# A change to a kernel

A Trainium2 kernel in Tile. Each change is traced through the code before it is run; then its result is given, and at the end why.

## The inputs

From the reference program:

~~~python
kernel_name = 'mk_cond_seq_d2_seqx_r2_6e005e'
~~~

The reference program's inputs, by name, type and shape:

~~~text
x: float32 [2, 2048, 512]
cond_1024: float32 [2, 512]
mask_BxSxSx11_ik0: int32 [2, 2048, 2048, 11]
L0_cond_Wq: float32 [512, 512]
L0_cond_bq: float32 [512]
L0_cond_Wk: float32 [512, 512]
L0_cond_bk: float32 [512]
L0_cond_Wv: float32 [512, 512]
L0_cond_bv: float32 [512]
L0_cond_Wo: float32 [512, 512]
L0_cond_bo: float32 [512]
L0_cond_Wln1: float32 [512, 1024]
L0_cond_bln1: float32 [1024]
L0_cond_Wln2: float32 [512, 1024]
L0_cond_bln2: float32 [1024]
L0_cond_W1: float32 [512, 2048]
L0_cond_b1: float32 [2048]
L0_cond_W2: float32 [2048, 512]
L0_cond_b2: float32 [512]
L1_cond_W_self: float32 [512, 1024]
L1_cond_b_self: float32 [512]
L1_cond_w_bias: float32 [11]
L1_cond_b_bias: float32 []
L1_cond_Wq: float32 [2, 512, 512]
L1_cond_bq: float32 [2, 512]
L1_cond_Wk: float32 [2, 512, 512]
L1_cond_bk: float32 [2, 512]
L1_cond_Wout: float32 [2, 16, 32, 512]
L1_cond_bout: float32 [2, 512]
~~~

## The kernel

This version passes the check below. Parts that the changes do not touch are left out, as marked.

~~~python
import math
from collections import deque
from contextlib import ExitStack, contextmanager
import concourse.bass as bass
import concourse.tile as tile
from concourse import mybir
from concourse.bass import ds, ts
from concourse.masks import make_identity
from concourse._compat import with_exitstack
F32 = mybir.dt.float32
F32R = mybir.dt.float32r
F16 = mybir.dt.float16
BF16 = mybir.dt.bfloat16
I32 = mybir.dt.int32
AF = mybir.ActivationFunctionType
ALU = mybir.AluOpType
AX = mybir.AxisListType
PSUM = bass.MemoryType.PSUM
DRAM = bass.MemoryType.DRAM
P = 128
B, S, D = 2, 2048, 512
KC = D // P
H, HD = 16, 32
NG = H // 4
FF = 2048
NFC = FF // P
NT = S // P
TB = 512
NTB = S // TB
NU = NTB * NT // 2
VC = 1 + 2 * HD
M = 20
L = 11
HM = H * M
NR = 4 * M
GR = 36
SCALE = 1.0 / math.sqrt(HD)
TOP = 14 * math.log(2.0) / SCALE
EPS = 1e-5
SHARES = 0.52, 0.8
LOW, WEIGH = 9, 11
EQ = 4
WHOLE = (14, 1), (32, 2)
XLAG = 5
PACES = {0: 0.9, 1: 1.25, 2: 1.25, 17: 0.8, 18: 0.42, 28: 0.55}
NEG = 9000000000000000.0
class Op:
    __slots__ = ("index", "engine", "calls", "kind", "cost", "after", "deps", "left", "next",
                 "start", "wait", "port", "behind", "last")
def region(ap, home):
    t = ap.tensor
    if isinstance(t, bass.DRamTensorHandle) or t.space == DRAM:
        box, at = [], ap.offset
        for k in range(len(t.shape)):
            step = math.prod(t.shape[k + 1:])
            i, at = divmod(at, step)
            ext = sum((c - 1) * (s // step) for s, c in ap.ap
                      if s and s >= step and (k == 0 or s < step * t.shape[k]))
            box += [i, i + 1 + ext]
            if i + ext >= t.shape[k]:
                return t.name, tuple(v for n in t.shape for v in (0, n))
        return t.name, tuple(box)
    size = math.prod(t.shape[1:])
    width = mybir.dt.size(ap.dtype)
    p0, f0 = divmod(ap.offset, size)
    p1, f1 = p0 + 1, f0 + 1
    for s, c in ap.ap:
        if s and s % size == 0:
            p1 += (c - 1) * (s // size)
        else:
            f1 += (c - 1) * s
    f0, f1 = f0 * width, f1 * width
    if t.space == PSUM:
        return home[t.name], (0, P, f0 // BANK * BANK, -(-f1 // BANK) * BANK)
    return home.get(t.name, t.name), (p0, p1, f0, f1)
def meet(a, b):
    return all(a[i] < b[i + 1] and b[i] < a[i + 1] for i in range(0, len(a), 2))
def covers(a, b):
    return all(a[i] <= b[i] and b[i + 1] <= a[i + 1] for i in range(0, len(a), 2))
class Use:
    def __init__(self, tile, last):
        self.tile, self.writes, self.reads, self.all = tile, [], [], set()
        self.before = last.all if last is not None else ()
class Order:
    LATENCY = {"PE": dict(PE=0, ACT=230, DVE=290, POOL=270, SP=100),
# ... lines 86 to 89 left out
    def __init__(self, tc):
        self.tc, self.on, self.gate = tc, False, None
        self.ops, self.uses, self.home = [], {}, {}
        self.data = 0.0
        self.bundle = None
        self.free = dict.fromkeys(self.LATENCY, 0.0)
        self.kind = dict.fromkeys(self.LATENCY)
        self.port, self.owner = 0.0, None
    def add(self, engine, call, name, args, kw):
        op = self.bundle
        if op is None or op.calls and op.engine != engine:
            op = Op()
            op.engine, op.calls, op.cost, op.deps = engine, [], 0, {}
            op.index = len(self.ops)
            op.start = None
            op.port, op.behind, op.last = False, None, None
            self.ops.append(op)
        op.calls.append((call, args, kw))
        deps = op.deps
        given = [a for a in (*args, *kw.values()) if isinstance(a, bass.AP)]
        outs = [kw["out"]] if "out" in kw else [args[0]]
        if kw.get("accum_out") is not None:
            outs.append(kw["accum_out"])
        ins = [a for a in given if not any(a is o for o in outs)]
        c, op.after = cost(engine, name, outs[0], ins, kw)
        op.cost += c
        op.kind = kind(engine, name, args, ins)
        op.port = op.port or shares_port(engine, name, outs[0], ins, kw)
        def wait(other, read=False):
            if other is op:
                return
            if other.engine == engine and not other.after:
                late = self.LATENCY[engine][engine] if read else 0
            else:
                late = self.LATENCY[other.engine][engine] + other.after
                if op.kind in (HALF, SHORT):
                    late -= 106
            deps[other] = max(deps.get(other, 0), other.cost + late)
        for a, write in [(a, False) for a in ins] + [(a, True) for a in outs]:
            t, r = region(a, self.home)
            use = self.uses.get(t)
            if use is None or use.tile != a.tensor.name:
                use = self.uses[t] = Use(a.tensor.name, use)
            met = [other for box, other in use.writes if meet(box, r)]
# ... lines 134 to 152 left out
    def together(self, engine):
        op = self.bundle = Op()
        op.engine, op.calls, op.cost, op.deps, op.start = engine, [], 0, {}, None
        op.port, op.behind, op.last = False, None, None
        op.index = len(self.ops)
        self.ops.append(op)
        yield
        self.bundle = None
    def flush(self):
# ... lines 162 to 164 left out
        def ready(op):
            t = max((d.start + late + (d.wait if late else 0) for d, late in op.deps.items()),
                    default=0.0)
            heapq.heappush(pend[op.engine], (t, op.index, op))
        def port(op):
            if not op.port:
                return 0.0
            late = op.engine == "POOL" and self.owner is not None and self.owner.engine == "DVE"
            return self.port + late * self.LATENCY["DVE"]["POOL"]
# ... lines 174 to 186 left out
        while len(done) < len(self.ops):
# ... lines 188 to 218 left out
            if op.after:
                late = 0.0 if e == "SP" else 690.0
                begin = op.start + LAUNCH + late
                op.wait = max(0.0, self.data - begin)
                self.data = max(self.data, begin) + op.after - DONE - late
            done.append(op)
# ... lines 225 to 229 left out
        for op in done:
# ... lines 231 to 237 left out
            if op.behind is not None and op.engine == "POOL":
                self.tc.add_manual_dep(first.ins, op.behind.last.ins.name, mybir.DependencyInfo(
                    mybir.DependencyClass.Sync, mybir.DependencyReason.DATA), reason="port")
            op.calls = op.next = op.deps = None
        self.ops = []
AHEAD = 100.0
LAUNCH, DONE = 1000.0, 1800.0
BANK = 2048
HALF, SHORT = "half", "short"
SWITCH = {"PE": 90.0, "ACT": 1283.0}
def kind(engine, name, args, ins):
    if engine == "PE":
        wide = ins[0].dtype not in (F16, BF16)
        return F32 if wide else SHORT if math.prod(c for _, c in args[0].ap[1:]) < 128 else HALF
    if engine == "ACT" and name == "activation":
        f = args[2]
        return None if f in (AF.Identity, AF.Relu, AF.Square) else f
    return None
def shares_port(engine, name, out, ins, kw):
    if engine not in ("DVE", "POOL") or name == "dma_start":
        return False
    size = lambda a: math.prod(c for _, c in a.ap[1:])
    ours = [a for a in ins if size(a) > 1 or size(out) == 1]
    if engine == "POOL":
        return bool(ours)
    ours = [a for a in ours if getattr(a.tensor, "space", None) != PSUM]
    if name in ("tensor_copy", "tensor_scalar") and len(ours) == 1:
        return getattr(out.tensor, "space", None) != PSUM and kw.get("accum_out") is None
    return len(ours) > 1
def cost(engine, name, out, ins, kw):
    n = math.prod(c for _, c in out.ap[1:])
    if name == "dma_start":
        sizes = [mybir.dt.size(a.dtype) for a in (out, ins[0])]
        total = math.prod(c for _, c in out.ap) * max(sizes)
        row = min(a.ap[-1][1] * z if a.ap[-1][0] == 1 else z for a, z in zip((out, ins[0]), sizes))
        row = min(row, 16384)
        after = total / row * (9 + row / 24.5) / 16
        return (470.0, DONE + after) if engine == "SP" else (1040.0, DONE + 690.0 + after)
    pointers = sum(math.prod(c for _, c in a.ap[1:]) == 1 for a in ins) if n > 1 else 0
    n_in = max([n] + [math.prod(c for _, c in a.ap[1:]) for a in ins])
    psum = any(getattr(a.tensor, "space", None) == PSUM for a in ins)
    if engine == "PE":
# ... lines 280 to 282 left out
        passes = 1 if not wide else 2 if name == "transpose" else 4
        return max(25.0, n * 0.4167 * passes + 2.7), 0.0
    if engine == "ACT":
        return (52 if psum else 93) + 0.8325 * n + 93 * min(pointers, 1), 0.0
    if engine == "POOL":
        return (36 + 0.83 * n, 0.0) if not ins else (161 + 0.833 * n, 0.0) \
            if name == "tensor_scalar" else (146 + (1.89 if out.dtype != F32R else 2.1) * n, 0.0)
    fast = name in ("tensor_copy", "tensor_scalar", "memset") and not psum
    return 66 + (0.525 if fast else 1.05) * n_in + 60 * min(pointers, 2), 0.0
class Engine:
    def __init__(self, order, name, engine):
        self.order, self.name, self.engine = order, name, engine
    def __getattr__(self, name):
        call = getattr(self.engine, name)
        if not self.order.on:
            return call
        return lambda *args, **kw: self.order.add(self.name, call, name, args, kw)
class Slots:
    def __init__(self, order, pool, plan):
        self.order, self.pool, self.plan, self.turn = order, pool, plan, {}
    def __call__(self, tag, shape, dtype, name):
        ring = self.plan.get(tag, [tag])
        i = self.turn[tag] = self.turn.get(tag, -1) + 1
        slot = ring[i % len(ring)]
        t = self.pool.tile(shape, dtype, name=name, tag=slot)
        self.order.home[t.tensor.name] = slot
        return t
def places():
    w = lambda *ranges: [f"w{i}" for a, b in ranges for i in range(a, b)]
    h = lambda *ranges: [f"h{i}" for a, b in ranges for i in range(a, b)]
    el = [f"el{i}" for i in range(4)]
    q = [f"q{i}" for i in range(3)]
    plan = {
        "raw": q, "wv": [f"v{i}" for i in range(4)], "wg_a": w((5, 7)),
        "wg_b": ["w1"], "x_a": w((7, 9), (2, 4)), "vs_a": ["w4", "eh2", "w0"],
        "hh0": h((0, 4)), "hl0": h((4, 8)),
        "hh1": ["eh0"], "hl1": ["eh1"], "ones": ["el2"],
        "squares": ["l0"], "g_c": ["l1"], "g_b": ["l2"], "w2": ["vf0", "ab0", "el0", "el1"],
        "bnd": ["h9"], "mag": ["el3"], "part": ["eh2"], "mod_row": ["w9"],
        "va": w((2, 4), (0, 2)), "va_rest": ["l2", "l3"], "el": el,
        "ab": ["ab0", "ab1"], "sums": ["l0"], "os": ["l4", "l5"],
        "vs": w((4, 5)), "bv": ["vf1"], "bo": w((6, 7)), "qk2": w((15, 17)), "u2": ["h9"],
        "wg": w((5, 7)), "x": w((7, 9)), "uf": ["l1"], "vx": ["h8"],
        "m2": ["m2_0", "m2_1"], "m1": ["m1_0", "m1_1"], "tr": ["tr_0", "tr_1"],
        "m3": ["m3_0", "m3_1"], "mv": ["mv_0", "mv_1"], "rstd": ["rstd_0", "rstd_1"],
        "bn": ["bn_0", "bn_1"],
        "wo": [f"v{i}" for i in range(4)], "xr": ["vf0", "vf1"], "ob": ["h8", "h9"],
        "oo2": w((15, 17)), "x1_a": w((7, 9)), "ob_b": ["l0"], "oo2_b": ["v2"],
        "w": w((4, 6), (7, 9), (2, 4), (14, 15), (11, 13), (9, 10), (15, 17), (10, 11), (13, 14),
               (0, 2)),
        "w8": ["eh0", "eh1"], "w16": q, "gh": h((0, 4), (8, 9)), "gl": h((4, 8), (9, 10)),
        "x1": ["v0", "v1"], "wr": ["ab0", "ab1"] + el[2:4], "gf": el[0:2],
        "g2": ["eh2"], "b2": w((6, 7)), "res": el[2:4] + ["ab0", "ab1"],
        "wbl": ["l0"], "ai": ["l1", "vf0", "vf1"], "af": ["l2"], "cv": ["l3"], "lab1": ["l4", "l5", "l6", "l7"],
        "cvt": ["v3"], "oo": ["v2"],
        "fw": ["vf0", "vf1"], "fv": ["ab0", "ab1"], "fs": ["v2"], "fq": ["l0", "l1", "l2", "l3"],
        "ws": ["ab0", "ab1"] + el[2:4], "ft": ["v2"],
        "kbd": ["l4", "l5", "l6", "l7"], "gc": ["l4", "l5", "l6", "l7"], "kv": ["v3"], "kh": ["m1_0", "m1_1"],
        "x2t": ["vf0", "vf1", "ab0", "ab1"], "oos": ["l0", "l1", "l2", "l3"], "sc": ["v0", "v1", "v2"],
        "rwr": ["v3"], "gar": ["h2"], "gmx": ["mv_0", "mv_1"], "gsm": ["tr_0", "tr_1"], "o": el[2:4],
    }
    return plan
@with_exitstack
def transformer_then_graph_attention(
    ctx, tc, x, condT, mask, Wq, bqC, Wk, bkC, Wv, bv, Wo, bo, Wln1, bln1C, Wln2, bln2C,
    W1, b1C, W2, b2, WselfN, WselfT, bselfC, brows, wbias, bbias, gWqT, gbqC, gWkT, gbkC,
    gWoutT, kmask, gmask, out,
):
    nc = tc.nc
    const = ctx.enter_context(tc.tile_pool(name="const", bufs=1))
    dram = ctx.enter_context(tc.tile_pool(name="dram", bufs=1, space=DRAM))
    sb_pool = ctx.enter_context(tc.tile_pool(name="slots", bufs=1))
    ps_pool = ctx.enter_context(tc.tile_pool(name="banks", bufs=1, space=PSUM))
    ident = const.tile([P, P], F32, name="ident", tag="ident")
    make_identity(nc, ident)
    order = Order(tc)
    T, V, A, G, Q = (Engine(order, n, e) for n, e in (
        ("PE", nc.tensor), ("DVE", nc.vector), ("ACT", nc.scalar), ("POOL", nc.gpsimd),
        ("SP", nc.sync)))
    sb = Slots(order, sb_pool, places())
    bank = Slots(order, ps_pool, {
        "up": ["s0", "s1", "s2", "av", "misc"], "late": ["av", "misc"], "st": ["s0", "s1", "s2"], "mx0": ["x0", "x1"],
        "mx1": ["x2"], "ph": ["x1", "x2", "av"], "gs": ["misc", "s0", "s1"], "gp": ["s2", "x0"],
        "pg": ["x1", "x2", "av"]})
    def fixed(shape, name, dtype=F32):
        return const.tile(shape, dtype, name=name, tag=name)
    def load(t, src):
        Q.dma_start(out=t, in_=src)
        return t
    def copy(eng, dst, src):
        if eng is A:
            A.copy(dst, src)
        elif eng is G:
            G.tensor_scalar(dst, src, 1.0, 0.0, ALU.mult, ALU.add)
        else:
            V.tensor_copy(dst, src)
    def split(hi, lo, src, eh, el):
        copy(eh, hi, src)
        el.tensor_tensor(lo, src, hi if hi.dtype == F16 else hi.bitcast(F32), ALU.subtract)
    def mm3(acc, lh, ll, rh, rl, start, stop):
        T.matmul(acc, lhsT=lh, rhs=rh, start=start, stop=False)
        T.matmul(acc, lhsT=lh, rhs=rl, start=False, stop=False)
        T.matmul(acc, lhsT=ll, rhs=rh, start=False, stop=stop)
    kpf = lambda w: w.rearrange("(k p) f -> p k f", p=P)
    eps = fixed([P, 1], "eps")
    G.memset(eps, EPS)
    mods = fixed([P, 2, 2 * KC, B], "mods")
    qb_c = fixed([P, B, KC, 2], "qb_c")
    gsum = fixed([P, B * NT], "gsum")
    qk_dram = [[dram.tile([2, D, S], F16, name=f"qk_{b}_{w}", tag=f"qk_{b}_{w}")
                for w in range(2)] for b in range(B)]
    ud_dram = [dram.tile([2, D, S // 2], F16, name=f"ud_{b}", tag=f"ud_{b}") for b in range(B)]
    h_dram = [[dram.tile([2, KC, P, TB], F32, name=f"h_{b}_{tb}", tag=f"h_{b}_{tb}")
               for tb in range(NTB)] for b in range(1)]
    vx_dram = [dram.tile([2 * P, D], F32, name=f"vx_{b}", tag=f"vx_{b}") for b in range(B)]
    v_dram = [dram.tile([S, H * VC], F16, name=f"v_{b}", tag=f"v_{b}") for b in range(B)]
    o_dram = [[dram.tile([S, P], F32, name=f"o_{b}_{g}", tag=f"o_{b}_{g}")
               for g in range(NG)] for b in range(B)]
    x1_dram = [dram.tile([TB, D], F32, name=f"x1_{i}", tag=f"x1_{i}") for i in range(B * NTB)]
    x2_dram = [dram.tile([TB, D], F32, name=f"x2_{i}", tag=f"x2_{i}") for i in range(B * NTB)]
    lab_dram = [dram.tile([P, 4 * M], F32, name=f"lab_{i}", tag=f"lab_{i}") for i in range(B * NT)]
    w_dram = [[dram.tile([P, 2 * KC * P], F32, name=f"w_{n}_{g}", tag=f"w_{n}_{g}")
               for g in range(NG)] for n in range(2)]
    vmul_dram = dram.tile([1, D], F32, name="vmul_row", tag="vmul_row")
    cond_dram = dram.tile([B, D], F32, name="cond_row", tag="cond_row")
    row_dram = [dram.tile([P, 32], F16, name=f"row_{n}", tag=f"row_{n}") for n in range(4)]
    def load_x(b, tb, tag):
        return [load(sb(tag, [P, 2, D], F32, f"x_{b}_{tb}_{i}"),
                     x[b, tb * TB + i * TB // 2:tb * TB + (i + 1) * TB // 2, :]
                     .rearrange("(t p) f -> p t f", p=P)) for i in range(2)]
    order.on = True
    cond_t = load(fixed([P, KC, B], "cond_t"), condT)
    bln = [load(fixed([P, 2 * KC], f"bln{i}"), bc) for i, bc in enumerate((bln1C, bln2C))]
    bqk = fixed([P, 2, KC], "bqk")
    for i, src in enumerate((bqC, bkC)):
        load(bqk[:, i], src)
    x_first = [load_x(0, 0, "x_a")]
# ... lines 420 to 423 left out
    w_qk = [w_qk[:, 0:2 * KC * P].rearrange("p (n k f) -> p n k f", n=2, k=KC),
            w_qk[:, 2 * KC * P:].rearrange("p (n k f) -> p n k f", n=2, k=KC)]
    def load_qk(i, cols):
        for n, src in enumerate((Wq, Wk)):
            load(w_qk[i][:, n], kpf(src)[:, :, cols])
    def raw_qk(g):
        return w_qk[0] if g == 0 else w_qk[1][:, :, :, ts(g - 1, P)]
# ... lines 431 to 436 left out
    def modulation(i, oc, w, pm):
        for k in range(KC):
            T.matmul(pm[:, 0:B], lhsT=w(k), rhs=cond_t[:, k, :], start=(k == 0),
                     stop=(k == KC - 1))
        yield
        V.tensor_scalar(mods[:, i, oc, :], pm[:, 0:B], bln[i][:, oc:oc + 1],
                        1.0 if oc < KC else 0.0, ALU.add, ALU.add)
        yield
    n_up = [0]
    def up():
        n_up[0] += 1
        return bank("up", [P, TB], F32, f"up_{n_up[0]}")
    def late():
        n_up[0] += 1
        return bank("late", [P, TB], F32, f"late_{n_up[0]}")
    def misc():
        n_up[0] += 1
        return bank("misc", [P, TB], F32, f"misc_{n_up[0]}")
# ... lines 455 to 483 left out
            w2 = sb("w2", [P, 2, KC, P], BF16, f"w2_{g}")
# ... lines 485 to 504 left out
    def split_weights(n, g, tag):
        t = sb(tag, [P, 2, KC, P], F32R, f"w{n}_{g}")
        for i in range(2):
            k2 = slice(2 * i, 2 * i + 2)
            split(t[:, 0, k2], t[:, 1, k2], raw_qk(g)[:, n, k2], A, V if g == 0 and n else G)
        return t
    def store_weights(n, g, t):
        Q.dma_start(out=w_dram[n][g], in_=t.bitcast(F32).rearrange("p v k c -> p (v k c)"))
# ... lines 513 to 517 left out
            w2 = sb("w2", [P, 2, D], BF16, f"w2_v{i}")
# ... lines 519 to 523 left out
        A.activation(bnd, bound, AF.Sqrt, scale=1024.0)
# ... lines 525 to 542 left out
    def later_weights():
        for n in range(2):
            store_weights(n, 0, w_first[n])
            yield
        for g in range(1, NG):
            for n in range(2):
                store_weights(n, g, split_weights(n, g, "wg_b"))
                yield
    def statistics(src, n, name, mv=None, rs=None):
        mv = sb("mv", [P, n, 2], F32, f"mv_{name}") if mv is None else mv
        rs = sb("rstd", [P, n], F32, f"rs_{name}") if rs is None else rs
        for i in range(n):
            st = sb("bn", [P, 6], F32, f"st_{name}_{i}")
            V.bn_stats(st, src(i))
            V.bn_aggr(mv[:, i, :], st)
            yield mv, rs
        A.activation(rs, mv[:, :, 1], AF.Sqrt, bias=eps)
        V.reciprocal(rs, rs)
        yield mv, rs
    HOLD = "hold"
# ... lines 563 to 581 left out
    whole = []
    def features(b, tb, p, name):
        if p:
            whole[:] = [sb(f"h{v}1", [P, KC, TB], F32R, f"h{v}_{b}_{tb}") for v in "hl"]
            return [[t[:, c] for c in range(KC)] for t in whole]
        return [[sb(f"h{v}{p}", [P, TB], F32R, f"h{v}_{b}_{tb}_{c}{name}") for c in range(KC)]
                for v in "hl"]
    def first_norm(b, tb, ps, xt, fast, to, stats=None):
        to[b, tb] = features(b, tb, tb % 2 if fast else 0, "")
        hi, lo = to[b, tb]
        yield from norm_block(ps, xt, 0, b, f"a{b}_{tb}", lambda c: hi[c], lambda c: lo[c],
                              stats)
        for v in range(2 if b == 0 else 0):
            if fast and tb % 2:
                Q.dma_start(out=h_dram[b][tb][v].rearrange("c p t -> p c t"), in_=whole[v].bitcast(F32))
            else:
                for c in range(KC):
                    Q.dma_start(out=h_dram[b][tb][v, c], in_=to[b, tb][v][c].bitcast(F32))
    def reload(b, tb, to, name):
        to[b, tb] = features(b, tb, 0, name)
        for c in range(KC):
            for v in range(2):
                Q.dma_start(out=to[b, tb][v][c].bitcast(F32), in_=h_dram[b][tb][v, c])
    def project(b, tb, ps, hi, lo, fast, groups=range(NG), values=True):
        side = deque()
        def aside():
            if side:
                side.popleft()()
        def product(operands):
# ... lines 611 to 614 left out
            for k in range(KC):
                lh, ll, rh, rl = operands(k)
                for v, (a, c) in enumerate(((lh, rh), (lh, rl), (ll, rh))):
                    T.matmul(pp, lhsT=a, rhs=c, start=(k == 0 and v == 0),
                             stop=(k == KC - 1 and v == 2))
# ... lines 620 to 624 left out
        def scaled(w, g, pp):
            A.activation(pp, pp, AF.Identity, bias=bqk[:, w, g:g + 1], scale=qk_scale[:, w, g:g + 1])
        def finish_q(g, pp, dst):
            scaled(0, g, pp)
            o2 = sb("qk2", [P, 2, TB], F16, f"q2_{b}_{tb}_{g}")
            def one():
                split(o2[:, 0, :], o2[:, 1, :], pp, A, V)
                Q.dma_start(out=dst, in_=o2)
            side.append(one)
        def finish_k(g, pp, dst):
            scaled(1, g, pp)
            o2 = sb("qk2", [P, 2, TB], F16, f"k2_{b}_{tb}_{g}")
            k1 = sb("uf", [P, TB // 2], F32, f"uf_{b}_{tb}_{g}")
            u2 = sb("u2", [P, 2, TB // 2], F16, f"u2_{b}_{tb}_{g}")
            first, second = pp[:, 0:TB // 2], pp[:, TB // 2:TB]
            def one():
                A.copy(k1, first)
                split(o2[:, 0, :], o2[:, 1, :], pp, A, V)
                Q.dma_start(out=dst, in_=o2)
            def two():
                V.tensor_tensor(second, second, k1, ALU.subtract)
            def three():
                split(u2[:, 0], u2[:, 1], second, A, V)
                Q.dma_start(out=ud_dram[b][:, ts(g, P), ts(tb, TB // 2)]
                            .rearrange("v p t -> p v t"), in_=u2)
            side.extend((one, two, three))
        for g in groups:
            for w in range(2):
                if fast:
                    wg = w_first[w]
                else:
                    wg = sb("wg", [P, 2, KC, P], F32R, f"wg_{b}_{tb}_{g}_{w}")
                    Q.dma_start(out=wg.bitcast(F32).rearrange("p v k c -> p (v k c)"),
                                in_=w_dram[w][g])
                wgh, wgl = ([wg[:, v, k, :] for k in range(KC)] for v in range(2))
                for pp in product(lambda k: (wgh[k], wgl[k], hi[k], lo[k])):
                    yield
# ... lines 662 to 664 left out
        def finish_v(t, pp):
            vs = sb("vs_a" if fast else "vs", [P, H, VC], F16, f"vs_{b}_{tb}_{t}")
            v3 = pp.rearrange("p (h d) -> p h d", d=HD)
            if tb * TB // P + t >= NT - 2:
                vx = sb("vx", [P, D], F32, f"vx_{b}_{t}")
                A.copy(vx, pp)
                Q.dma_start(out=vx_dram[b][t % 2 * P:(t % 2 + 1) * P], in_=vx)
            def high():
                copy(A, vs[:, :, 1:1 + HD], v3)
                G.memset(vs[:, :, 0:1], 1.0)
            def low():
                V.tensor_tensor(vs[:, :, 1 + HD:VC], v3, vs[:, :, 1:1 + HD], ALU.subtract)
                Q.dma_start(out=v_dram[b][tb * TB + t * P:tb * TB + (t + 1) * P, :],
                            in_=vs.rearrange("p h c -> p (h c)"))
            side.extend((high, low))
        for t in range(4 if values else 0):
            for pp in product(lambda k: (hi[k][:, ts(t, P)], lo[k][:, ts(t, P)],
                                         w_v[0][k // 2][:, k % 2, :],
                                         w_v[1][k // 2][:, k % 2, :])):
                yield
            V.tensor_tensor(pp, pp, bv_b, ALU.add)
            finish_v(t, pp)
            yield
        while side:
            aside()
            yield
    KS = 3 * HD + 2
    VT = 7
    ONE = 2.0 ** 14
    kst, qst, ust = [None] * 3, [None, None], []
    def stacks(i):
        kst[i] = sb(f"w{9 + i}", [KS, 2, 2, TB], F16, f"kst_{i}")
        if i < 2:
            qst[i] = sb(f"w{12 + i}", [KS, 2, 2, TB], F16, f"qst_{i}")
        if i == 0:
            ust.append(sb("w14", [3 * HD, 2, 2, TB], F16, "ust"))
        ones = sb("ones", [2, TB], F16, f"ones_{i}")
        G.memset(ones, ONE)
        for j in range(2):
            for a in range(2):
                Q.dma_start(out=kst[i][3 * HD:KS, j, a], in_=ones)
    top_c = fixed([P, 1], "top_c")
    G.memset(top_c, TOP / ONE)
    hl_p = [fixed([P, 32], f"hl_{i}", F16) for i in range(2)]
    for i in range(2):
        G.memset(hl_p[i], 0.0)
    xas = [fixed([P, 2, 4, 1 + HD], f"xa_{i}") for i in range(2)]
    for i in range(2):
        G.memset(xas[i], 1.0)
    heads = [(b, h) for b in range(B) for h in range(H)]
    N = len(heads) * NU
    gates = {}
    pe = {}
    va, m2s, sts, avs, mxs = {}, {}, {}, {}, {}
    es, ehs, els = [], [], {}
    def put(dst, src, low):
        for v, part in enumerate((0, 1, 0) if low == 1 else (0, 0, 1)):
            Q.dma_start(out=dst[v * HD:(v + 1) * HD], in_=src[part])
    def load_queries(n, j):
        b, h = heads[n]
        put(qst[n % 2][:, j].rearrange("p a t -> p (a t)"),
            qk_dram[b][0][:, ts(h, HD), ts(j, 2 * TB)], 2)
    def load_keys(n, j):
        b, h = heads[n]
        put(kst[n % 3][:, j].rearrange("p a t -> p (a t)"),
            qk_dram[b][1][:, ts(h, HD), ts(j, 2 * TB)], 1)
    def load_differences(n, j, both=False):
        b, h = heads[n]
        t = slice(j * TB, (j + 1 + both) * TB)
        put(ust[0][:, n % 2].rearrange("p j t -> p (j t)")[:, t], ud_dram[b][:, ts(h, HD), t], 1)
    def load_values(b, g):
        va[b, g] = [sb("va" if i < 2 else "va_rest", [P, min(VT, NT - VT * i), 4 * VC], F16,
                       f"va_{b}_{g}_{i}") for i in range(-(-NT // VT))]
        for i, t in enumerate(va[b, g]):
            r = slice(VT * i * P, min(VT * i + VT, NT) * P)
            Q.dma_start(out=t, in_=v_dram[b][r, g * 4 * VC:(g + 1) * 4 * VC]
                        .rearrange("(t p) c -> p t c", p=P))
        for a in range(2):
            Q.dma_start(out=xas[g % 2][:, a, :, 1:1 + HD],
                        in_=vx_dram[b][ts(a, P), ts(g, P)].rearrange("p (h d) -> p h d", d=HD))
    def piece(m):
        return (0, *first[m]) if m < NU else (m // NU, m % NU // 2, m % 2)
    def pair_scores(m, c):
        n, t, half = piece(m)
        mxs[m, c] = bank(f"mx{c}", [P, TB], F32, f"mx{c}_{m}")
        T.matmul(mxs[m, c], lhsT=qst[n % 2][0:3 * HD, t // 8, t % 8 // 4, ts(t % 4, P)],
                 rhs=ust[0][:, n % 2, half] if c else kst[n % 3][0:3 * HD, half, :, 0:TB // 2],
                 start=True, stop=True)
    def magnitude(m):
        ab = sb("ab", [P, TB], F32, f"ab_{m}")
        A.activation(ab, mxs.pop((m, 1)), AF.Relu)
        mxs[m] = ab
    def largest(m):
        n, t, half = piece(m)
        if n not in m2s:
            m2s[n] = sb("m2", [P, NT, 2], F32, f"m2_{n}")
        sums = sb("sums", [P, TB], BF16, f"sums_{m}")
        V.tensor_tensor_reduce(out=sums, in0=mxs.pop((m, 0)), in1=mxs.pop(m), scale=1.0,
                               scalar=-3.4e38, op0=ALU.add, op1=ALU.max,
                               accum_out=m2s[n][:, t, half:half + 1])
    def largest_rows(n, j):
        m1 = sb("m1", [P, 8], F32, f"m1_{n}_{j}")
        m3 = sb("m3", [P, 8], F32, f"m3_{n}_{j}")
        V.tensor_reduce(m1, m2s[n][:, j * 8:(j + 1) * 8, :], AX.X, ALU.max)
        hl = hl_p[j]
        A.activation(m3, m1, AF.Identity, bias=top_c, scale=-1.0 / ONE)
        A.copy(hl[:, 0:8], m3)
        G.tensor_tensor(hl[:, 8:16], m3, hl[:, 0:8], ALU.subtract)
        tr = sb("tr", [P, 32], F16, f"tr_{n}_{j}")
        V.transpose(tr, hl)
        rd = row_dram[n % 2 * 2 + j]
        Q.dma_start(out=rd, in_=tr)
        Q.dma_start(out=qst[n % 2][3 * HD:KS, j].rearrange("v i t -> v (i t)")
                    .rearrange("v (j a c) -> v j a c", a=4, c=32),
                    in_=rd.rearrange("(a v j) c -> v j a c", a=4, v=4)[0:2])
    def scores(i):
        n, qb, kt = i // (2 * NU), i // 2 % NU // 8, i % 16
        sts[i] = bank("st", [P, TB], F32, f"st_{i}")
        T.matmul(sts[i], lhsT=kst[n % 3][:, kt // 8, kt % 8 // 4, ts(kt % 4, P)],
                 rhs=qst[n % 2][:, qb // 2, qb % 2], start=True, stop=True)
    def split_tiles(u):
        whole = next(w for end, w in WHOLE if u // NU < end)
        return min(2, max(0, NT - whole - u % 8 * 2))
    def exponents(i):
        u = i // 2
        gates[u] = A.activation(es[u // EQ % 3][:, u % EQ, ts(i % 2, TB)], sts.pop(i), AF.Exp,
                                scale=SCALE)
    def high_parts(i):
        n = sum(split_tiles(i * EQ + k) for k in range(EQ)) * TB
        e, eh = (t[i % 3].rearrange("p u c -> p (u c)") for t in (es, ehs))
        G.dma_start(out=eh[:, 0:n], in_=e[:, 0:n])
    def low_parts(u):
        e, eh = es[u // EQ % 3][:, u % EQ], ehs[u // EQ % 3][:, u % EQ]
        n = split_tiles(u) * TB
        if n == 0:
            return
        el = els[u] = sb("el", [P, 2 * TB], F16, f"el_{u}")
        cd = int(n * SHARES[u >= N - NU]) // 16 * 16
        G.tensor_tensor(el[:, cd:n], e[:, cd:n], eh[:, cd:n], ALU.subtract)
        V.tensor_tensor(el[:, 0:cd], e[:, 0:cd], eh[:, 0:cd], ALU.subtract)
    def weigh_whole(u):
        n, qb, kp = u // NU, u % NU // 8, u % 8
        b, h = heads[n]
        e, av = es[u // EQ % 3][:, u % EQ], avs.get(0)
        for a in range(split_tiles(u), 2):
            with order.together("PE"):
                for q in range(4):
                    T.matmul(av[:, q, 0:1 + HD], lhsT=e[:, a * TB + q * P:a * TB + (q + 1) * P],
                             rhs=xas[h // 4 % 2][:, a, h % 4], start=False, stop=False,
                             skip_group_check=True)
    def weigh(u):
        n, qb, kp = u // NU, u % NU // 8, u % 8
        b, h = heads[n]
        g, hh = h // 4, h % 4
        nt = split_tiles(u)
        last = nt > 0 and (kp == 7 or split_tiles(u + 1) == 0)
        if nt == 0:
            return
        eh, el = ehs[u // EQ % 3][:, u % EQ], els.pop(u)
        if kp == 0:
            avs[0] = bank("av", [P, 4, VC + 1], F32, f"av_{n}_{qb}")
        av = avs[0]
        with order.together("PE"):
            for a in range(nt):
                kt = 2 * kp + a
                v = va[b, g][kt // VT][:, kt % VT, hh * VC:(hh + 1) * VC]
                for q in range(4):
                    qs = slice(a * TB + q * P, a * TB + (q + 1) * P)
                    T.matmul(av[:, q, 0:VC], lhsT=eh[:, qs], rhs=v,
                             start=(kp == 0 and a == 0 and q == 0), stop=False,
                             skip_group_check=True)
                    T.matmul(av[:, q, 0:1 + HD], lhsT=el[:, qs], rhs=v[:, 0:1 + HD],
                             start=False, stop=(last and a == nt - 1 and q == 3),
                             skip_group_check=True)
        if not last:
            return
        o = sb("os", [P, 4, HD], F32, f"os_{n}_{qb}")
        V.tensor_reduce(o, av[:, :, 1:VC].rearrange("p q (v d) -> p q d v", v=2), AX.X, ALU.add)
        rec = av[:, :, VC]
        V.reciprocal(rec, av[:, :, 0])
        V.tensor_tensor(o, o, rec.unsqueeze(2).to_broadcast([P, 4, HD]), ALU.mult)
        Q.dma_start(
            out=o_dram[b][g][ts(qb, TB), ts(hh, HD)].rearrange("(t p) f -> p t f", p=P), in_=o)
    def loads(u):
        n, i = u // NU, u % NU
        if n + 2 < len(heads):
            if i == 9:
                load_differences(n + 2, 0, both=True)
            if i in (1, 5):
                load_keys(n + 2, i // 4)
            if i in (15, 31):
                load_queries(n + 2, i // 16)
        if n % 4 == 3 and n + 1 < len(heads) and i == 1:
            b, h = heads[n + 1]
            load_values(b, h // 4)
    class Background:
        def __init__(self, steps):
            self.steps, self.pace, self.due = steps, 0.0, 0.0
        def step(self):
            self.due += self.pace
            while self.due >= 1:
                self.due -= 1
                next(self.steps, None)
        def rest(self):
            for _ in self.steps:
                pass
    def attend(n, work=None):
        for u in range(n * NU, (n + 1) * NU):
            i, m = u % NU, u + NU
            for a in range(2):
                exponents(2 * u + a)
# ... lines 876 to 889 left out
            if u >= XLAG:
                weigh_whole(u - XLAG)
            if m < N and i in (NU // 2 - 1, NU - 1):
                largest_rows(n + 1, i // (NU // 2))
            loads(u)
            if work is not None:
                order.gate = gates.get(u - 2)
                work.step()
                order.gate = None
    wo = {}
    def output_weights():
        for g in range(NG):
            t = wo[g] = sb("wo", [P, 2, D], F32R, f"wo_{g}")
            r = load(sb("xr", [P, D], F32, f"wo_raw_{g}"), Wo[ts(g, P), :])
            G.tensor_scalar(r, r, vmul[0][:, g:g + 1], None, ALU.mult)
            yield
            split(t[:, 0], t[:, 1], r, A, V)
            yield
    def output(ps, b, groups, bo_b, tail=""):
        ng = len(groups)
        def loaded(t):
            i, r = b * NTB + t // 4, ts(t % 4, P)
            ob = sb("ob" + tail, [P, ng, P], F32, f"ob_{b}_{groups[0]}_{t}")
            for k, g in enumerate(groups):
                Q.dma_start(out=ob[:, k, :], in_=o_dram[b][g][ts(t, P), :])
            xr = sb("xr", [P, D], F32, f"xr_{b}_{groups[0]}_{t}")
            Q.dma_start(out=xr, in_=x[b, ts(t, P), :] if 0 in groups else x1_dram[i][r, :])
            return ob, xr
# ... lines 918 to 970 left out
    def second_norm(ps, i, xtag):
        xt = [load(sb(xtag, [P, 2, D], F32, f"x1_{i}_{j}"),
                   x1_dram[i][j * TB // 2:(j + 1) * TB // 2].rearrange("(t p) f -> p t f", p=P))
              for j in range(2)]
        yield
        hi, lo = h2[i] = [], []
        def new(to, name):
            to.append(sb(name, [P, TB], F32R, f"{name}_{i}_{len(to)}"))
            return to[-1]
        yield from norm_block(ps, xt, 1, i // NTB, f"m{i}", lambda c: new(hi, "gh"),
                              lambda c: new(lo, "gl"))
    h1 = {}
    first = [(t, a) for t0 in (0, NT // 2) for a in range(2) for t in range(t0, t0 + NT // 2)]
    def first_largest(m):
        pair_scores(m, 1)
        pair_scores(m, 0)
        magnitude(m)
        largest(m)
    def early(n, j):
        for f in (load_differences, load_queries, load_keys):
            f(n, j)
    def beside(work, others, every):
        for i, _ in enumerate(work):
            if i % every == every - 1:
                for other in others:
                    next(other, None)
        for other in others:
            for _ in other:
                pass
    def norm(tb):
        xt = x_first[tb] if tb < 2 else load_x(0, tb, "x_a")
        return first_norm(0, tb, up, xt, True, h1)
    def some(tb, groups, values, ps=up):
        return project(0, tb, ps, *h1[0, tb], True, groups, values)
# ... lines 1005 to 1042 left out
    def rest_of(b, groups):
        for tb in range(NTB):
            reload(b, tb, h1, f"_{groups[0]}")
            yield
            yield from project(b, tb, misc, *h1.pop((b, tb)), False, groups, False)
    mv1, rs1 = fixed([P, NT, 2], "mv_all"), fixed([P, NT], "rs_all")
    def second_statistics():
        for tb in range(NTB):
            xt = load_x(1, tb, "x")
            yield
            for i in range(4):
                st = sb("bn", [P, 6], F32, f"st_b_{tb}_{i}")
                V.bn_stats(st, xt[i // 2][:, i % 2, :])
                V.bn_aggr(mv1[:, tb * 4 + i, :], st)
                yield
    def second_batch():
        A.activation(rs1, mv1[:, :, 1], AF.Sqrt, bias=eps)
        V.reciprocal(rs1, rs1)
        for tb in range(NTB):
            xt = load_x(1, tb, "x")
            yield
            yield from first_norm(1, tb, misc, xt, False, h1,
                                  (mv1[:, tb * 4:tb * 4 + 4], rs1[:, tb * 4:tb * 4 + 4]))
            yield from project(1, tb, misc, *h1.pop((1, tb)), False)
    def to_half():
        yield from rest_of(0, (1,))
        others = second_statistics()
        for i, _ in enumerate(rest_of(0, (2, 3))):
            yield
            if i % 6 == 5:
                next(others, None)
        for _ in others:
            pass
        yield from second_batch()
    def from_half():
        yield from later_setup(misc)
        yield from output_weights()
        bo_b = from_half.bo_b = load(sb("bo", [P, D], F32, "bo_b"), bo.partition_broadcast(P))
        yield from output(misc, 0, range(NG), bo_b)
        yield from second_norm(misc, 0, "x1_a")
# ... lines 1083 to 1098 left out
    def ps_h():
        n_up[0] += 1
        return bank("ph", [P, TB], F32, f"ph_{n_up[0]}")
    po = [bank(n, [P, TB], F32, f"po_{n}") for n in ("s0", "s1", "s2", "x0")]
    def weight(shape, name):
        return sb("w", shape, F32R, name)
    w1h, w1l, w2h, w2l = [], [], [], []
# ... lines 1106 to 1131 left out
    def labels():
        wbl = load(sb("wbl", [P, M * L], F32, "wbl"), wbias)
        bb = load(fixed([P, 1], "bb"), bbias)
        LC = 16
# ... lines 1136 to 1173 left out
    NCH = 2 * HM // P
    HC = -(-P // (2 * M))
    NB = 3
    NQ = -(-2 * KC // NB)
    wx_dram = dram.tile([2, P, KC, D], F32, name="wx_dram", tag="wx_dram")
    gq_dram = [dram.tile([2, P, 2 * KC, HM], F32, name=f"gq_{b}", tag=f"gq_{b}") for b in range(B)]
    gv_dram = [dram.tile([2, H, 2, M, HD], F32, name=f"gv_{b}", tag=f"gv_{b}") for b in range(B)]
    gt_dram = [dram.tile([KC, P, D], F32, name=f"gt_{d}", tag=f"gt_{d}") for d in range(2)]
    uc_dram = [dram.tile([2, 2, 2, HM], F32, name=f"uc_{b}", tag=f"uc_{b}") for b in range(B)]
    def folded():
        n_f = [0]
        def fw(src):
            n_f[0] += 1
            return load(sb("fw", list(src.shape), F32, f"fw_{n_f[0]}"), src)
        def fv(src):
            n_f[0] += 1
            return load(sb("fv", list(src.shape), F32, f"fv_{n_f[0]}"), src)
        def spill(dst, shape, src, eh, el):
            n_f[0] += 1
            both = sb("fs", [shape[0], 2, *shape[1:]], F32R, f"fs_{n_f[0]}")
            for v in range(2):
                t = both[:, v]
                if v == 0:
                    hi = t
                    copy(eh, t, src)
                else:
                    el.tensor_tensor(t, src, hi.bitcast(F32), ALU.subtract)
                Q.dma_start(out=dst(v), in_=t.bitcast(F32))
# ... lines 1202 to 1312 left out
    def graph_weights():
        gm = load(fixed([P, NCH, HC], "gm"), gmask)
        for b in range(B):
# ... lines 1316 to 1331 left out
            if b == 0:
                for c in range(2):
                    for v in range(2):
                        t = weight([P, 2, D], f"wx_{v}_{c}")
                        Q.dma_start(out=t.bitcast(F32), in_=wx_dram[v][:, ts(c, 2), :])
                        wx.append(t)
                    yield
            if b == 0:
                t = [weight([P, NCH, HC, HD], f"gv_{v}") for v in range(2)]
            else:
                t = sb("w8", [P, 2, NCH, HC, HD], F32R, "gv_1")
# ... lines 1343 to 1354 left out
    w_work = mlp_weights()
    next(w_work)
    next(w_work)
    fold_work, graph_work = folded(), graph_weights()
    last_exp = gates[N - 1]
    g2_t = sb("g2", [P, 2, 2, TB], F32R, "g2")
    for i in range(B * NTB):
        hi, lo = h2.pop(i)
        nxt = second_norm(misc, i + 1, "x1") if i + 1 < B * NTB else None
        held = None
        gs = {}
        def mlp_out(fc):
            g2 = gs.pop(fc)
            for t in range(4):
                mm3(po[t], g2[0][:, ts(t, P)], g2[1][:, ts(t, P)], w2h[fc // 2][:, fc % 2, :],
                    w2l[fc // 2][:, fc % 2, :], fc == 0, fc == NFC - 1)
        def residual(t):
            rt = load(sb("res", [P, D], F32, f"res_{i}_{t}"), x1_dram[i][ts(t, P), :])
            G.tensor_tensor(rt, rt, b2_b, ALU.add)
            return rt
        for fc in range(NFC):
            if fc % 2 == 0:
                next(w_work, None)
            ph = ps_h()
            f = ts(fc % 2, P)
            for k in range(KC):
                mm3(ph, w1h[fc // 2][:, k, f], w1l[fc // 2][:, k, f], hi[k], lo[k],
                    k == 0, k == KC - 1)
            if fc == NFC - 1 and nxt is not None:
                for _ in nxt:
                    pass
# ... lines 1386 to 1388 left out
            order.gate = last_exp
            last_gelu = A.activation(gf, ph, AF.Gelu, bias=b1_c[:, fc:fc + 1])
            order.gate = None
            g2 = gs[fc] = g2_t[:, fc % 2, 0], g2_t[:, fc % 2, 1]
            split(g2[0], g2[1], gf, V, V)
            if nxt is not None and held is None:
                held = next(nxt, None)
            if i == 0:
                for _ in range(7):
                    next(out_work, None)
            elif i <= NTB:
                for _ in range(2):
                    next(lab_work, None)
            elif i < B * NTB - 1:
                for _ in range(2):
                    next(fold_work, None)
            elif fc >= 4:
                next(graph_work, None)
        res = [residual(t) for t in range(4)]
        mlp_out(NFC - 2)
        mlp_out(NFC - 1)
        for t in range(4):
            V.scalar_tensor_tensor(res[t], po[t], 0.0, res[t], ALU.add, ALU.add,
                                   accum_out=gsum[:, i * 4 + t:i * 4 + t + 1])
            Q.dma_start(out=x2_dram[i][ts(t, P), :], in_=res[t])
        for j, work in ((0, out_work), (NTB, lab_work), (B * NTB - 2, fold_work),
                        (B * NTB - 1, graph_work)):
            if i == j:
                for _ in work:
                    pass
    def psum():
        n_up[0] += 1
        return bank("pg", [P, TB], F32, f"pg_{n_up[0]}")
    ucr = [weight([GR, 2, HM], f"ucr_{b}") for b in range(B)]
    rwr = sb("rwr", [GR, B, D], F32R, "rwr")
    gars = sb("gar", [GR, 4, P], F32R, "gar")
    gate = fixed([P, B * NT], "gate")
    gate_t = fixed([B * NT, P], "gate_t", F32R)
    V.tensor_scalar(gate, gsum, 0.0, None, ALU.not_equal)
    pt = psum()
    T.matmul(pt[0:B * NT, 0:P], lhsT=gate, rhs=ident, start=True, stop=True)
    V.tensor_copy(gate_t, pt[0:B * NT, 0:P])
    G.memset(rwr.bitcast(F32), 0.0)
    for b in range(B):
        G.memset(ucr[b].bitcast(F32), 0.0)
        for v, r in enumerate((0, 32)):
            Q.dma_start(out=ucr[b][r:r + 2].bitcast(F32), in_=uc_dram[b][v])
    G.memset(gars.bitcast(F32), 0.0)
    for r in (0, 32):
        G.memset(gars[r:r + 4].bitcast(F32), 1.0)
    rows = sb("w", [4, B, D], F32, "rows")
    for b in range(B):
        Q.dma_start(out=rows[0:1, b, :], in_=cond_dram[b:b + 1])
        Q.dma_start(out=rows[1:4, b, :], in_=brows)
    V.tensor_copy(rwr[0:4], rows)
    V.tensor_tensor(rwr[32:36], rows, rwr[0:4].bitcast(F32), ALU.subtract)
    t = sb("w16", [P, 4, 2, KC, P], F32R, "x2h")
    x2h = [t[:, j] for j in range(4)]
    t = sb("w16", [P, 4, NCH, P], F32R, "wtt")
    wtt = [t[:, j] for j in range(4)]
    def graph_load(i):
        b, t = i // NT, i % NT
        x2t = load(sb("x2t", [P, D], F32, f"x2_{i}"), x2_dram[i // 4][ts(i % 4, P), :])
        oo = sb("oos", [P, 2, 2, M], F32, f"oo2_{i}")
        Q.dma_start(out=oo.rearrange("p o d m -> p (o d m)"), in_=lab_dram[i])
        ga = gars[:, i % 4]
        for r in (0, 32):
            Q.dma_start(out=ga[r:r + 1].bitcast(F32), in_=gate_t[i:i + 1].bitcast(F32))
        px = psum()
        for c in range(KC):
            T.transpose(px[:, ts(c, P)], x2t[:, ts(c, P)], ident)
        xh, xl = x2h[i % 4][:, 0], x2h[i % 4][:, 1]
        split(xh, xl, px.rearrange("p (c t) -> p c t", c=KC), A, V)
        return x2t, oo, ga, xh, xl
    def graph_scores(i, x2t, oo, ga, xh, xl):
        b = i // NT
        w = sb("sc", [P, H, 2, M], F32, f"sc_{i}")
        for d in range(2):
            pa_ = bank("gs", [P, TB], F32, f"gs_{i}_{d}")
            for k in range(KC):
                u = d * KC + k
                mm3(pa_[:, 0:HM], xh[:, k, :], xl[:, k, :], gq[b][0][u // NB][:, u % NB, :],
                    gq[b][1][u // NB][:, u % NB, :], k == 0, False)
            T.matmul(pa_[:, 0:HM], lhsT=ga, rhs=ucr[b][:, d, :], start=False, stop=True)
            V.tensor_tensor(w[:, :, d], pa_[:, 0:HM].rearrange("p (h m) -> p h m", m=M),
                            oo[:, 0, d].unsqueeze(1).to_broadcast([P, H, M]), ALU.mult)
        G.tensor_add(w, w, oo[:, 1].unsqueeze(1).to_broadcast([P, H, 2, M]))
        wf = w.rearrange("p h d m -> p (h d) m")
        mx = sb("gmx", [P, 2 * H], F32, f"gmx_{i}")
        V.tensor_reduce(mx, wf, AX.X, ALU.max)
        G.tensor_sub(wf, wf, mx.unsqueeze(2).to_broadcast([P, 2 * H, M]))
        order.gate = last_gelu
        A.activation(wf, wf, AF.Exp)
        order.gate = None
        sm = sb("gsm", [P, 2 * H], F32, f"gsm_{i}")
# ... lines 1484 to 1487 left out
    def graph_outputs(i, x2t, xh, xl, ga, w):
        b, t = i // NT, i % NT
        wth, wtl = wtt[i % 2 * 2], wtt[i % 2 * 2 + 1]
        wf = w.rearrange("p h d m -> p (h d m)")
        for c0, c1 in ((0, 3), (3, NCH)):
            pt = psum()
            for c in range(c0, c1):
                T.transpose(pt[:, ts(c - c0, P)], wf[:, ts(c, P)], ident)
            split(wth[:, c0:c1], wtl[:, c0:c1],
                  pt[:, 0:(c1 - c0) * P].rearrange("p (c t) -> p c t", t=P), A, V)
        pp = bank("gp", [P, TB], F32, f"gp_{i}")
        for k in range(KC):
            mm3(pp, xh[:, k, :], xl[:, k, :], wx[k // 2 * 2][:, k % 2, :],
                wx[k // 2 * 2 + 1][:, k % 2, :], k == 0, False)
        T.matmul(pp, lhsT=ga, rhs=rwr[:, b, :], start=False, stop=False)
        for c in range(NCH):
            f = slice(c * P // (2 * M) * HD, (c * P // (2 * M) + HC) * HD)
            mm3(pp[:, f], wth[:, c], wtl[:, c], *(gv[b][v][:, c].rearrange("p h f -> p (h f)")
                                                  for v in range(2)), False, c == NCH - 1)
        o = sb("o", [P, D], F32, f"o_{i}")
        V.scalar_tensor_tensor(o, pp, 0.0, x2t, ALU.max, ALU.add)
        Q.dma_start(out=out[b, ts(t, P), :], in_=o)
    loaded, weighed = {}, {}
    for i in range(B * NT + 3):
        if i < B * NT:
            loaded[i] = graph_load(i)
        if 1 <= i <= B * NT:
            weighed[i - 1] = graph_scores(i - 1, *loaded.pop(i - 1))
        if i >= 3:
            graph_outputs(i - 3, *weighed.pop(i - 3))
    order.flush()
def kernel(**inputs):
# ... lines 1520 to 1525 left out
    cols = lambda a: np.ascontiguousarray(a.reshape(-1, P).T)
# ... lines 1527 to 1532 left out
    args = {
# ... lines 1534 to 1542 left out
        "wbias": np.broadcast_to(np.tile(g("w_bias"), M), (P, M * L)),
# ... lines 1544 to 1551 left out
    for name, a in args.items():
        a = np.ascontiguousarray(a)
        arrays[f"in_{name}"] = a
        aps[name] = nc.dram_tensor(f"in_{name}", a.shape, mybir.dt.from_np(a.dtype),
                                   kind="ExternalInput").ap()
    aps["out"] = nc.dram_tensor("out_0", (B, S, D), F32, kind="ExternalOutput").ap()
# ... lines 1558 to 1562 left out
~~~

## The check

Each version is built for the chip and then run in the instruction-level simulator with its race detector on. The run must end, and the outputs must be finite and agree with the reference within bounds. A version can fail by a data race, a semaphore race, a deadlock, NaN or inf, wrong values, a read of memory that it has not written, or a refusal by the build. The simulator fills memory that was never written with NaN and refuses most reads of bytes that still belong to an earlier tile. Tile gives a tile its slot at its first write; tiles of one tag take their slots in the order in which the code first writes them, while other ready work may be reordered; a deadlock over slots is found when the kernel is built.

## Change 1, to the kernel above

~~~diff
--- before.py
+++ after.py
@@ -40,7 +40,7 @@
 SHARES = 0.52, 0.8
 LOW, WEIGH = 9, 11
 EQ = 4
-WHOLE = (14, 1), (32, 2)
+APART = (14, 0, 1), (32, 0, 2)
 XLAG = 5
 PACES = {0: 0.9, 1: 1.25, 2: 1.25, 17: 0.8, 18: 0.42, 28: 0.55}
 NEG = 9000000000000000.0
@@ -322,7 +322,7 @@
         "va": w((2, 4), (0, 2)), "va_rest": ["l2", "l3"], "el": el,
         "ab": ["ab0", "ab1"], "sums": ["l0"], "os": ["l4", "l5"],
         "vs": w((4, 5)), "bv": ["vf1"], "bo": w((6, 7)), "qk2": w((15, 17)), "u2": ["h9"],
-        "wg": w((5, 7)), "x": w((7, 9)), "uf": ["l1"], "vx": ["h8"],
+        "wg": w((5, 7)), "x": w((7, 9)), "uf": ["l1"], "vx": ["h8"], "ep": ["ep0", "h8"],
         "m2": ["m2_0", "m2_1"], "m1": ["m1_0", "m1_1"], "tr": ["tr_0", "tr_1"],
         "m3": ["m3_0", "m3_1"], "mv": ["mv_0", "mv_1"], "rstd": ["rstd_0", "rstd_1"],
         "bn": ["bn_0", "bn_1"],
@@ -708,7 +708,7 @@
     hl_p = [fixed([P, 32], f"hl_{i}", F16) for i in range(2)]
     for i in range(2):
         G.memset(hl_p[i], 0.0)
-    xas = [fixed([P, 2, 4, 1 + HD], f"xa_{i}") for i in range(2)]
+    xas = [fixed([P, 2, 4, 1 + HD], f"xa_{i}") for i in range(1)]*2
     for i in range(2):
         G.memset(xas[i], 1.0)
     heads = [(b, h) for b in range(B) for h in range(H)]
@@ -716,7 +716,7 @@
     gates = {}
     pe = {}
     va, m2s, sts, avs, mxs = {}, {}, {}, {}, {}
-    es, ehs, els = [], [], {}
+    es, ehs, els, parts = [], [], {}, {}
     def put(dst, src, low):
         for v, part in enumerate((0, 1, 0) if low == 1 else (0, 0, 1)):
             Q.dma_start(out=dst[v * HD:(v + 1) * HD], in_=src[part])
@@ -783,10 +783,19 @@
         T.matmul(sts[i], lhsT=kst[n % 3][:, kt // 8, kt % 8 // 4, ts(kt % 4, P)],
                  rhs=qst[n % 2][:, qb // 2, qb % 2], start=True, stop=True)
     def split_tiles(u):
-        whole = next(w for end, w in WHOLE if u // NU < end)
-        return min(2, max(0, NT - whole - u % 8 * 2))
+        return min(2, max(0, NT - sum(apart(u)) - u % 8 * 2))
+    def apart(u):
+        return next(t for end, *t in APART if u // NU < end)
+    def in_bank(i):
+        return i % NT >= NT - apart(i // 2)[1]
     def exponents(i):
         u = i // 2
+        if in_bank(i):
+            st = sts.pop(i)
+            gates[u] = A.activation(st, st, AF.Exp, scale=SCALE)
+            t = parts[i] = sb("ep", [P, 2, TB], F16, f"ep_{i}")
+            split(t[:, 0], t[:, 1], st, A, V)
+            return
         gates[u] = A.activation(es[u // EQ % 3][:, u % EQ, ts(i % 2, TB)], sts.pop(i), AF.Exp,
                                 scale=SCALE)
     def high_parts(i):
@@ -807,11 +816,19 @@
         b, h = heads[n]
         e, av = es[u // EQ % 3][:, u % EQ], avs.get(0)
         for a in range(split_tiles(u), 2):
+            t = parts.pop(2 * u + a, None)
             with order.together("PE"):
                 for q in range(4):
-                    T.matmul(av[:, q, 0:1 + HD], lhsT=e[:, a * TB + q * P:a * TB + (q + 1) * P],
-                             rhs=xas[h // 4 % 2][:, a, h % 4], start=False, stop=False,
-                             skip_group_check=True)
+                    if t is None:
+                        T.matmul(av[:, q, 0:1 + HD], lhsT=e[:, a * TB + q * P:a * TB + (q + 1) * P],
+                                 rhs=xas[h // 4 % 2][:, a, h % 4], start=False, stop=False,
+                                 skip_group_check=True)
+                        continue
+                    kt = 2 * kp + a
+                    v = va[b, h // 4][kt // VT][:, kt % VT, h % 4 * VC:(h % 4 + 1) * VC]
+                    for k, cols in enumerate((VC, 1 + HD)):
+                        T.matmul(av[:, q, 0:cols], lhsT=t[:, k, ts(q, P)], rhs=v[:, 0:cols],
+                                 start=False, stop=False, skip_group_check=True)
     def weigh(u):
         n, qb, kp = u // NU, u % NU // 8, u % 8
         b, h = heads[n]
~~~

### Trace

**Step 1, hunks in order.**
- `WHOLE` becomes `APART = (14, 0, 1), (32, 0, 2)`.
- `places()` gains the tag `"ep": ["ep0", "h8"]`. Slot `ep0` is new and `h8` exists already.
- `xas` becomes one tile listed twice.
- A dict `parts` is added.
- `split_tiles` uses `sum(apart(u))`. `apart` and `in_bank` are new, and `exponents` gets a second path: Exp in place in the `st` bank (s0, s1, s2), then a split into an `ep` tile [P, 2, TB] F16.
- `weigh_whole` pops `parts` and multiplies the fp16 halves with `va`, into the `av` bank.

**Step 2, counts.** `for end, *t in APART` gives t = [0, 1] for heads 0..13 and [0, 2] for heads 14..31. The sums 1 and 2 equal the old `WHOLE`, so `split_tiles` is unchanged. `in_bank(i)` tests i % 16 >= 15, then i % 16 >= 14. With i = 2u + a this is kt. Head 0: i = 15, u = 7. Head 14: kt 14 and 15, both in u % 8 = 7. `weigh_whole` loops `a in range(split_tiles(u), 2)`: a = 1 for the early heads, a = 0, 1 for the late ones. The keys `2 * u + a` match exactly, so `t is None` never holds.

**Step 3, columns of `es` no longer written.** Could `high_parts` read them? For a group u % 8 = 4..7 in an early head, n = (2+2+2+1)·512 = 7·512 and the unwritten part starts at 7·512. For a late head n = 6·512. `low_parts` uses `n = split_tiles(u) * TB`. No printed read reaches the unwritten columns.

**Step 4, `xas`.** One buffer now serves both parities of g, and `load_values` for the next group overwrites it during head n % 4 == 3. The only printed reader is the `t is None` branch, which step 2 shows is dead. The two memsets and the later DMAs write one tile, and its writes are tracked. Harmless.

**Step 5, operands in `exponents`.** `A.activation(st, st, ...)` writes fp32 to PSUM, a 4-byte dtype. `A.copy` reads PSUM and writes F16 to SBUF. `V.tensor_tensor(lo, st, hi)` has one PSUM input and one SBUF input, legal since only two PSUM tensor inputs are barred. `hi.dtype == F16` avoids the bitcast. The exponent is capped near 2^14 = 16384 by `TOP`, inside fp16. ACT and DVE share the bank one after the other: the DVE subtract needs `hi`, which the ACT copy writes.

**Step 6, matmuls in `weigh_whole`.** For kt = 15: `va[...][15 // 7 = 2][:, 1, ...]`. The third value tile has min(7, 16 - 14) = 2 rows, so indices 0 and 1 are in range. The columns are 1, 32 high, 32 low = VC = 65. The high half of e multiplies all 65, the low half the first 33, the same products as `weigh`. Both operands are fp16.
`start=False` needs the bits: `weigh` at kp 0 starts the bank once at q = 0, and the other columns find clear bits and overwrite. The Trainium skill's PSUM page describes this one-`first_mm` idiom. With lag `WEIGH = 11`, kp 0 of block qb comes at u = 8qb + 11. `weigh_whole` for u' = 8qb + 7 comes at 8qb + 12. The last `weigh` (kp 6 or 7) comes at 8qb + 17 or 18. The exact calls in `attend` are left out, but the lags fit. Values are right if the `ep` tile survives.

**Step 7, life of `va`.** `load_values` runs at head n % 4 == 3, i = 1, into alternate pairs w2,w3 / w0,w1 and l2 / l3. The overwritten group was last used at the start of head n - 3, so the new reads at lag 5 fall within the life `weigh` at lag 11 already needs.

**Step 8, `ep` slots by hand.** Early heads make one `ep` per 8 steps: block 0 in `ep0`, block 1 in `h8`, block 2 in `ep0`. That makes 14·4 = 56 tiles, an even number, so late heads start at `ep0`: kt 14 in `ep0`, kt 15 in `h8`, every 8 steps. Each tile is written at step u and read last at u + 5 (`XLAG`). In late heads `h8` is thus held from 8q + 7 to 8q + 12 and free for only about 3 steps of each 8.

**Step 9, who else holds `h8` meanwhile?** `"vx": ["h8"]`, `"ob": ["h8", "h9"]`, and `"gh"` as fifth slot.
`second_batch` calls `project(1, tb, misc, ...)` with values, so in tb 3 at t = 2, 3 `finish_v` makes two `vx` tiles in `h8` as background work.
`from_half` runs `output(misc, 0, range(NG), bo_b)`, also background. `loaded(t)` makes `sb("ob" + tail, ...)` with tail "", 16 tiles, every second one in `h8`: eight of them. Each is filled by four DMAs and consumed by later work of a generator advanced by `work.step()` at a pace of 0.8 or 0.42 per step. Two yields at 0.42 already span about 5 steps.

**Step 10, do the lives overlap?** For no overlap each of eight `ob` lives must fit wholly in a 3-step window of 8. Nothing printed ties `output` steps to u % 8. The body of `output` is left out, so its yields cannot be counted, but a multi-step life makes an overlap all but sure: `ob` written, `ep` written, `ob` read; or `ep` written, `ob` written, `ep` read at +5.

**Step 11, what follows.** `add` keeps one `Use` per slot; `if use is None or use.tile != a.tensor.name` opens a new one depending on the former's accesses. With interleaved tiles it chains the returning read of the first tile behind the second tile's write. The single slot instead demands that the second tile's first write follow every reader of the first. These orders oppose each other.
Take `ob` live: ACT's copy into `ep` waits for the PE reads of `ob`, placed after it. The `st` bank of this i is held until DVE has read it, and of three banks the third next score needs it. PE cannot pass that score, and behind it sit the background reads of `ob`. If the planned order per engine is kept, that is a cycle. The emission lines of `flush` are partly left out; were the order only a hint, readers could be pulled ahead.

**Step 12, space.** Growth is `ep0` 2·512·2 = 2048 bytes, minus one `xa` of 2·4·33·4 = 1056: net 992 bytes per partition. The full total cannot be formed. `h8` is 2048 bytes for `vx` and `ob` and does not grow.

**Step 13, weighing.** Arithmetic, bits, columns and operands close. The open fault is `h8`: `ep` tiles live five steps across background work whose `vx` and `ob` tiles use the same single slot. The protection is slot release, so the expected form is not wrong data but a wait that cannot be met, found at the build. A build refusal for space is a smaller risk. A pass needs a scheduler free to move the readers forward. The forecast is a deadlock over slot `h8`.

Verdict before the run: it deadlocks (chance of passing: 27 in 100).

### Result

The version deadlocked.

~~~text
DeadlockException: Deadlock detected!
Tile va_1_1_0_5565 (needed by I-27196, InstDMACopy from kernel.py::233) is waiting for a slot of tag 'w0' of pool 'slots' (bufs=1); all of that tag's slots are held by va_0_3_0_3517.
Tile va_1_2_0_6595 (needed by I-30923, InstDMACopy from kernel.py::233) is waiting for a slot of tag 'w2' of pool 'slots' (bufs=1); all of that tag's slots are held by va_1_0_0_4555.
Tile wln2_3_5131 (needed by I-28153, InstDMACopy from kernel.py::233) is waiting for a slot of tag 'h9' of pool 'slots' (bufs=1); all of that tag's slots are held by wln2_1_5068.
Tile b2_b_8784 (needed by I-41701, InstDMACopy from kernel.py::233) is waiting for a slot of tag 'w6' of pool 'slots' (bufs=1); all of that tag's slots are held by bo_b_5629.
Tile ai_0_0_3_8997 (needed by I-42734, InstDMACopy from kernel.py::233) is waiting for a slot of tag 'l1' of pool 'slots' (bufs=1); all of that tag's slots are held by ai_0_0_0_8986.
Tile va_1_1_1_5566 (needed by I-27258, InstDMACopy from kernel.py::233) is waiting for a slot of tag 'w1' of pool 'slots' (bufs=1); all of that tag's slots are held by va_0_3_1_3518.
Tile va_1_2_1_6596 (needed by I-31014, InstDMACopy from kernel.py::233) is waiting for a slot of tag 'w3' of pool 'slots' (bufs=1); all of that tag's slots are held by va_1_0_1_4556.
Tile vx_1_2_4184 (needed by I-24770, InstTensorCopy from kernel.py::233) is waiting for a slot of tag 'h8' of pool 'slots' (bufs=1); all of that tag's slots are held by ep_863_4159.
Tile st_874_4194 (needed by I-24790, InstMatmult from kernel.py::233) is waiting for a slot of tag 's1' of pool 'banks' (bufs=1); all of that tag's slots are held by st_871_4185.
If the tiles on a line above must be live at the same time, raise bufs= for their tag or give some of them another tag.
  line 1575, in kernel: with tile.TileContext(nc) as tc:
~~~

## Trying a fix

Steps 8 to 11 found it: `vx_1_2` waits for `h8` under `ep_863`, whose PE reads follow `st_874`, itself waiting for `st_871` behind ACT's `vx` copy. `ep` needs two slots without background tiles; printed tags use `l6`, `l7` only after attention, replacing `ep0` too.

~~~diff
--- before.py
+++ after.py
@@ -323,5 +323,5 @@
         "ab": ["ab0", "ab1"], "sums": ["l0"], "os": ["l4", "l5"],
         "vs": w((4, 5)), "bv": ["vf1"], "bo": w((6, 7)), "qk2": w((15, 17)), "u2": ["h9"],
-        "wg": w((5, 7)), "x": w((7, 9)), "uf": ["l1"], "vx": ["h8"], "ep": ["ep0", "h8"],
+        "wg": w((5, 7)), "x": w((7, 9)), "uf": ["l1"], "vx": ["h8"], "ep": ["l6", "l7"],
         "m2": ["m2_0", "m2_1"], "m1": ["m1_0", "m1_1"], "tr": ["tr_0", "tr_1"],
         "m3": ["m3_0", "m3_1"], "mv": ["mv_0", "mv_1"], "rstd": ["rstd_0", "rstd_1"],
~~~

Late heads hold two `ep` tiles for five of eight steps, and two slots cover that. `h8` is left to `vx`, `ob` and `gh`. `l6` and `l7` are named only by `lab1`, `kbd` and `gc`, likely all after attention. Each may grow to 2048 bytes, but dropping `ep0` keeps the total no larger than with a new `ep1`. Space or a hidden use of these slots remains the risk; a pass is more likely. Chance of passing: 77 in 100.

The patched version passed the check.

The run confirms that moving `ep` off `h8` cures the fault for the check; nothing of the change is given up, and the patched version was not run on a chip. The PE and ACT order in the cause, and "likely all after attention", rest partly on left-out lines. The pass shows that the slots fit and that no wait closes a cycle. It does not show whether `ep0` with a new `ep1` would fit.

## Why change 1 failed

The message shows the rule at work: a tile cannot take a slot while another tile holds it. The release of a tile waits for its last reader. Where the planned order per engine is kept, a cycle arises when that reader stands behind work which needs something queued behind the waiting tile's first write. Before the change Exp wrote straight into `es`, so no attention tile with a lagged read lived in `h8`, and the background tiles there waited only for one another.

On a chip. The build stops while the instructions are being ordered, so no program exists and nothing reaches a chip.

The trace in hindsight. The forecast was right. Steps 8 and 9 decided it: an `ep` tile holds its slot for five steps while `"vx": ["h8"]` is written in the background. Step 8 states the window for the late heads, but the wait came in head 13, an early one, where only every second block uses `h8`. Counted from zero, `ep_863` is tile 53, which is odd and takes `h8`; `vx_1_2` is tb 3, t = 2.

Step 11 chose another pair: "ACT's copy into `ep` waits for the PE reads of `ob`". The message shows the `vx` copy waiting while `ep_863` holds the slot. The bank in the message is held by `st_871`, with 871 mod 16 = 7, so it is not an in-bank tile: it waits for its ordinary Exp on ACT and not for a DVE read.

Steps 6, 9, 10 and 11 leaned on left-out lines of `attend`, `output` and `flush`. The result answers the doubt in step 11: the readers were not pulled far enough ahead to avoid the cycle. The patched version keeps the in-bank path and the shared `xas`, and passes. Its outputs agree with steps 2, 5 and 6 on counts, operands and products, and the space risk of step 13 did not come about with `l6` and `l7`.

To carry over. When a change puts a pipelined tile into a slot that background work also uses, list every tag on that slot. Then follow both engine queues between the tile's write and its lagged last read, looking for a first write to the same slot that stands ahead of work the read depends on.
